# Hybrid transformer block: two attention layers, top-k indexer, routed experts

A Trainium2 kernel in raw Bass, and a series of changes to it. Each change is traced through the code, then its result is given.

The kernel loads the tokens, runs a first attention layer, a routed feed-forward layer, a top-k sparse attention layer and a second feed-forward layer, with every engine programmed separately inside one `nc.Block()`. Outside the main loop, the `Banks` object hands out the eight PSUM banks in rotation; `ready` counts fills by the tensor engine and `freed` counts reads by the scalar or vector engine. The sparse attention is a `Fori` over the batch whose body walks 32 units of (indexer head group, query tile), and each engine works on different units at fixed lags. In that loop banks 0 and 1 hold indexer products, 2 and 3 row-maximum scores, 4 and 5 transposed scores, 6 outputs, and 7 transposed maxima and outputs. Counting semaphores such as `ld_ready`, `mx_ready`, `mx_read`, `ft_ready` and `o_ready` order producers, consumers and buffer reuse.

## The inputs

The reference program's inputs, by name, type and shape:

~~~text
L0_attn_a_x: float32 [2, 1024, 128]
L0_attn_a_W_q: float32 [1024, 128]
L0_attn_a_W_k: float32 [1024, 128]
L0_attn_a_W_v: float32 [1024, 128]
L0_attn_a_W_o: float32 [128, 1024]
L0_attn_b_W_Iq: float32 [128, 128]
L0_attn_b_W_Ik: float32 [128, 128]
L0_attn_b_W_Iw: float32 [4, 128]
L0_attn_b_gate_bias: float32 [4]
L0_attn_b_head_importance_bias: float32 [16]
L0_attn_b_W_q: float32 [128, 128]
L0_attn_b_W_k: float32 [128, 128]
L0_attn_b_W_v: float32 [128, 128]
L0_attn_b_W_gv: float32 [128, 128]
L0_attn_b_W_go: float32 [128, 128]
L0_attn_b_W_o: float32 [128, 128]
L0_ffn_router_w: float32 [8, 128]
L0_ffn_W1: float32 [8, 128, 512]
L0_ffn_b1: float32 [8, 512]
L0_ffn_W2: float32 [8, 512, 128]
L0_ffn_b2: float32 [8, 128]
~~~

## The kernel

This version passes the check below. Parts that the changes do not touch are left out, as marked.

~~~python
from contextlib import ExitStack
import concourse.bass as bass
import numpy as np
from concourse import mybir
F32 = mybir.dt.float32
BF16 = mybir.dt.bfloat16
I32 = mybir.dt.int32
ALU = mybir.AluOpType
ACT = mybir.ActivationFunctionType
AX_X = mybir.AxisListType.X
P = 128
BATCH, SEQ, D = 2, 1024, 128
TOKENS = BATCH * SEQ
TILES = TOKENS // P
QT = SEQ // P
GROUPS = TILES // 4
LN_EPS = 1e-5
HEADS_A, DK_A = 16, 64
CHUNKS_A = HEADS_A * DK_A // P
HEADS, HD = 16, 8
IDX_HEADS, D_IDX = 4, 32
HPI = HEADS // IDX_HEADS
TOP_ROUNDS = 32 // 8
SINK = 4
ROPE_BASE = 1250
PAIRS = BATCH * IDX_HEADS
SPLITS = 6
Q_PART = [0, 1, 2, 0, 1, 0]
K_PART = [0, 0, 0, 1, 1, 2]
M_ROWS = 2
STACK = M_ROWS + SPLITS * HD
VW = HD + 1
MASKED = -1.0e30
TAKEN = -3.0e38
FUTURE = -2.0e38
FLOOR = -1.0e38
SINK_KEY = 3.0e38
EXPERTS, FF = 8, 512
FC = FF // P
HALF = TILES // 2
CAP = 320
SLOTS = TOKENS + (EXPERTS - 1) * CAP
EROWS = 2 * P
EREST = CAP - EROWS
ORDER = [0, 2, 4, 6, 7, 5, 3, 1]
UNITS = [(hi, qt) for hi in range(IDX_HEADS) for qt in ORDER]
NU = len(UNITS)
def max_items(qt):
    w = P * (qt + 1)
    if w <= 256:
        n = 512 // w
        n = min(n, HPI)
        return [(h, n, 0, w) for h in range(0, HPI, n)]
    return [(h, 1, c, min(512, w - c)) for h in range(HPI) for c in range(0, w, 512)]
MX_BASE = [0]
KB_BASE = [0]
for _s, _qt in UNITS:
    MX_BASE.append(MX_BASE[-1] + len(max_items(_qt)))
    KB_BASE.append(KB_BASE[-1] + _qt + 1)
AHEAD = 2
LAG_BIAS, LAG_MAX, LAG_PV, LAG_OUT = 1, 2, 3, 4
SLOTS8 = 2 * TOP_ROUNDS
def share(items, slots, r):
    return items[len(items) * r // slots:len(items) * (r + 1) // slots] if 0 <= r < slots else []
EGROUPS = [(0, 512 * g, [P] * 4) for g in range(4)] + [
    (e, TOKENS + (e - 1) * CAP, [P, P, EREST]) for e in range(1, EXPERTS)]
EGROUPS = EGROUPS[4:] + EGROUPS[:4]
ETILE = []
_n = 0
for _g in EGROUPS:
    ETILE.append(_n)
    _n += len(_g[2])
GTILES = _n
ROPES = [(o, c) for b in range(BATCH) for o in range(2) for c in (2 * b, 2 * b + 1)]
class Banks:
    def __init__(self, ready, freed):
        self.ready, self.freed = ready, freed
        self.index, self.engine, self.nth, self.count = {}, [], [], {"act": 0, "dve": 0}
    def add(self, key, engine):
        self.index[key] = len(self.engine)
        self.engine.append(engine)
        self.count[engine] += 1
        self.nth.append(self.count[engine])
    def fill(self, pe, key):
        n = self.index[key]
        if n >= 8:
            pe.wait_ge(self.freed[self.engine[n - 8]], self.nth[n - 8])
        return n % 8
    def read(self, engine, key):
        n = self.index[key]
        engine.wait_ge(self.ready, n + 1)
        return n % 8
def hybrid_block(nc, x, Wq_a, Wk_a, Wv_a, Wo_a, W_Iq, W_Ik, gate_bias, W_q, W_k, W_v, W_gv, W_go, W_o,
                 router_w, W1, b1, W2, b2, rope_cos, rope_sin, out):
    with ExitStack() as ctx:
        def sb(name, shape, dt=F32):
            return ctx.enter_context(nc.sbuf_tensor(name, shape, dt))
        def sem(name):
            return ctx.enter_context(nc.semaphore(name))
        def dram(name, shape, dt=F32):
            return nc.dram_tensor(name, shape, dt, kind="Internal").ap()
        PS = ctx.enter_context(nc.psum_tensor("PS", [P, 8, 512], F32))
# ... lines 103 to 111 left out
        X = sb("X", [P, TILES, D])
        XN = sb("XN", [P, TILES, D])
        XNT = sb("XNT", [P, TOKENS])
# ... lines 115 to 131 left out
        G = sb("G", [P, BATCH, P])
        M = sb("M", [P, BATCH, P])
# ... lines 134 to 137 left out
        XG = arena[:, 0:GTILES * D].rearrange("p (j d) -> p j d", d=D)
        XGT = [arena[:, 4736 + 512 * i:4736 + 512 * (i + 1)] for i in range(2)]
        H = [arena[:, 5760 + 2048 * i:5760 + 2048 * (i + 1)].rearrange("p (f n) -> p f n", f=FC) for i in range(2)]
        KR = arena[:, 9856:9856 + 2048]
        ABOVE = [arena[:, 11904 + 512 * i:11904 + 512 * (i + 1)].bitcast(BF16) for i in range(3)]
        TIED = [arena[:, 13440 + 64 * i:13440 + 64 * (i + 1)].bitcast(BF16) for i in range(2)]
        EXPK = [arena[:, 1024 * i:1024 * (i + 1)] for i in range(2)]
        KEY = [arena[:, 2048 + 1024 * i:2048 + 1024 * (i + 1)] for i in range(3)]
        PROB = [arena[:, 5120 + 512 * i:5120 + 512 * (i + 1)] for i in range(4)]
        BIAS = [arena[:, 7168 + 512 * i:7168 + 512 * (i + 1)].bitcast(BF16) for i in range(4)]
        KS = [arena[:, 9216 + 1024 * i:9216 + 1024 * (i + 1)].bitcast(BF16)
              .rearrange("p (a n) -> p a n", a=2) for i in range(2)]
        QSw = [arena[:, 11264 + 2048 * i:11264 + 2048 * (i + 1)] for i in range(2)]
        QS = [v.bitcast(BF16).rearrange("p (a b n) -> p a b n", a=2, b=2) for v in QSw]
        IQ = [big[0:2 * D_IDX, 1, 1024 * i:1024 * (i + 1)] for i in range(2)]
        IK = [big[0:2 * D_IDX, 2, 1024 * i:1024 * (i + 1)] for i in range(2)]
        OT = [sb(f"OT{i}", [P, P]) for i in range(2)]
        VA = [sb(f"VA{i}", [P, QT * HPI * VW]) for i in range(2)]
        OST = [sb(f"OST{i}", [P, QT, HPI * HD]) for i in range(IDX_HEADS)]
        VALL = sb("VALL", [P, PAIRS, QT, HPI, VW])
        OALL = XNT[:, :].rearrange("p (n t c) -> p n t c", n=PAIRS, t=QT)
        GO = big[:, 0, :].rearrange("p (t d) -> p t d", d=D)
        SG = [sb(f"SG{i}", [P, D]) for i in range(2)]
        rcos = arena[:, 0:1024]
        rsin = arena[:, 1024:2048]
# ... lines 163 to 173 left out
        r8b = sb("r8b", [P, TILES, EXPERTS])
        ex = sb("ex", [P, TILES, EXPERTS])
        og = sb("og", [P, 2, TILES, EXPERTS])
        r1 = sb("r1", [P, 8, TILES])
        skey = sb("skey", [P, TILES])
        cs = sb("cs", [P, 2, EXPERTS])
        ovr = sb("ovr", [P, EXPERTS])
        ovp = sb("ovp", [P, EXPERTS])
        pos = sb("pos", [P, TILES], I32)
        XS = dram("XS", [SLOTS, D])
        YS = dram("YS", [SLOTS, D])
        qk_parts = dram("qk_parts", [2, 3, P, TOKENS], BF16)
        idx_qk = dram("idx_qk", [2, BATCH, P, SEQ])
        x_loaded = sem("x_loaded")
        wa_loaded = [sem(f"wa_loaded{i}") for i in range(4)]
        small_loaded = sem("small_loaded")
        experts_loaded = sem("experts_loaded")
        consts_set = sem("consts_set")
        pool_step = sem("pool_step")
# ... lines 193 to 225 left out
        LOOP_SEMS = [ld_ready, expk_ready, nexp_ready, key_ready, top_step, bias_ready, mx_ready, mx_read, mh_ready,
# ... lines 227 to 231 left out
        PREP = ["woT0", "woT1"] + [f"AT{i}" for i in range(4)] + [f"C{i}" for i in range(4)]
        for k in PREP:
            bk.add(k, "act")
        def plan_xt(k):
            for g in range(GROUPS):
                bk.add(("xT", k, g), "act")
        def plan_residual(k):
            for g in range(GROUPS):
                bk.add(("res", k, g), "dve")
# ... lines 241 to 276 left out
        LOOP_START = len(bk.engine)
# ... lines 278 to 282 left out
        Y_STORES = 16 * sum(1 + (rows[-1] < P) for _, _, rows in EGROUPS)
        LN_AT = {0: 0, 1: 1, 2: 2, 4: 3}
        block = ctx.enter_context(nc.Block())
        stacks = dram("stacks", [BATCH, 2, IDX_HEADS, 2, 2, HD, SPLITS, SEQ], BF16)
        stacks_by_row = stacks.rearrange("b o n a c d s t -> b o (n a c d) s t")
        stacks_by_head = stacks.rearrange("b o n a c d s t -> b o n c (d s) a t")
        idx_by_pair = dram("idx_by_pair", [2, PAIRS, D_IDX, SEQ])
        STACK_RUNS = [[(0, 3, 0), (3, 2, 0), (5, 1, 0)], [(0, 3, 0), (3, 2, 1), (5, 1, 2)]]
        VALLf = VALL[:, :, :, :, :].rearrange("p n t h v -> p (n t h v)")
        def stage_pair(sp, s, b, hi):
            n = IDX_HEADS * b + hi
            for o, dst in ((0, IQ[s]), (1, IK[s])):
                for half in range(2):
                    sp.dma_start(dst[D_IDX * half:D_IDX * (half + 1), :],
                                 idx_by_pair[o, bass.ds(n, 1)].rearrange("n d t -> (n d) t")).then_inc(staged_idx[s], 16)
            for par in range(2):
                r = 64 * par
                for o, dst in ((0, QS[s][:, :, par, :]), (1, KS[s])):
                    src = stacks_by_head[bass.ds(b, 1), o, hi, par].rearrange("b r a t -> (b r) a t")
                    sp.dma_start(dst[r + M_ROWS:r + STACK, :, :], src).then_inc(staged_qkv[s], 16)
                sp.dma_start(QS[s][r:r + M_ROWS, :, par, :], QS[s][r:r + M_ROWS, :, 1 - par, :]).then_inc(staged_qkv[s], 16)
            nv = QT * HPI * VW
            sp.dma_start(VA[s][:, :], VALLf[:, bass.ds(nv * n, nv)]).then_inc(staged_qkv[s], 16)
        IDX_DMAS, QKV_DMAS = 4, 7
        @block.sync
        def _(sp):
            xt = x.rearrange("b (t p) d -> p (b t) d", p=P)
            sp.dma_start(X[:, 0:8, :], xt[:, 0:8, :]).then_inc(x_loaded, 16)
            sp.dma_start(X[:, 8:16, :], xt[:, 8:16, :]).then_inc(x_loaded, 16)
            sp.dma_start(wa[3].rearrange("p c d -> p (c d)"), Wo_a).then_inc(wa_loaded[3], 16)
            for i, w in enumerate((Wq_a, Wk_a, Wv_a)):
                sp.dma_start(wa[i], w.rearrange("(c p) d -> p c d", p=P)).then_inc(wa_loaded[i], 16)
            for i, w in enumerate((W_Iq, W_Ik, W_q, W_k, W_v, W_gv, W_go, W_o)):
# ... lines 316 to 329 left out
            def ffn_io(f):
# ... lines 331 to 338 left out
                for g, (e, s0, rows) in enumerate(EGROUPS):
                    j, full = ETILE[g], sum(r == P for r in rows)
                    sp.wait_ge(y_ready, len(EGROUPS) * f + g + 1)
                    sp.dma_start(YS[s0:s0 + full * P, :].rearrange("(j p) d -> p j d", p=P), XG[:, j:j + full, :]
                                 ).then_inc(y_stored, 16)
# ... lines 344 to 350 left out
            for o in range(2):
                sp.wait_ge(idx_ready, GROUPS * (o + 1))
                for b in range(BATCH):
                    sp.dma_start(idx_by_pair[o, b * IDX_HEADS:(b + 1) * IDX_HEADS].rearrange("n d t -> (n d) t"),
                                 big[:, o, b * SEQ:(b + 1) * SEQ]).then_inc(idx_stored, 16)
            for i, (o, c) in enumerate(ROPES):
                t0 = (c % 2) * 512
                sp.wait_ge(parts_ready, i + 1)
                for s0, n, part in STACK_RUNS[o]:
                    src = parts[i % 3][:, part:part + n, :]
                    if n > 1 and o == 1:
                        src = parts[i % 3][:, part:part + 1, :].to_broadcast([P, n, 512])
                    sp.dma_start(stacks_by_row[c // 2, o][:, s0:s0 + n, t0:t0 + 512], src).then_inc(parts_stored[i], 16)
                if i == len(ROPES) // 2 - 1:
                    sp.wait_ge(idx_stored, 16 * 4)
                    sp.wait_ge(v_ready, TILES)
                    sp.wait_ge(stack_ready, 1)
                    for k in range(i + 1):
                        sp.wait_ge(parts_stored[k], 16 * len(STACK_RUNS[0]))
                    stage_pair(sp, 0, 0, 0)
            for k in range(len(ROPES) // 2, len(ROPES)):
                sp.wait_ge(parts_stored[k], 16 * len(STACK_RUNS[0]))
            def iteration(it, last):
                n0 = IDX_HEADS * it
# ... lines 375 to 399 left out
        def _(pool):
            steps = [0]
            def step(ins):
                steps[0] += 1
                ins.then_inc(pool_step, 1)
            def settle():
                pool.wait_ge(pool_step, steps[0])
# ... lines 407 to 452 left out
                step(pool.memset(KS[s][0:M_ROWS, :, :], 1.0))
                step(pool.memset(KS[s][64:64 + M_ROWS, :, :], 1.0))
            settle()
            pool.sem_inc(stack_ready, 1)
            for i in range(len(ROPES)):
                pool.wait_ge(part1_ready, i + 1)
                pool.tensor_tensor(parts[i % 3][:, 2, :], rsum[i % 3], parts[i % 3][:, 1, :], ALU.subtract
                                   ).then_inc(parts_ready, 1)
            pool.wait_ge(parts_ready, len(ROPES))
            for i in range(len(ROPES) - 3, len(ROPES)):
                pool.wait_ge(parts_stored[i], 48)
            with pool.Fori(0, BATCH) as it:
                def key(j):
                    hi, qt = UNITS[j]
                    w = P * (qt + 1)
                    kv = KEY[j % 3]
                    pool.wait_ge(nexp_ready, j + 1)
                    if j >= 3:
                        pool.wait_ge(bias_ready, j - 2)
                    pool.tensor_scalar(kv[:, 0:w], EXPK[j % 2][:, 0:w], FLOOR, 1.0, ALU.max, ALU.subtract
                                       ).then_inc(key_step, 1)
                    pool.wait_ge(key_step, 3 * j + 1)
                    pool.affine_select(out=kv[:, w - P:w], in_=kv[:, w - P:w], pattern=[[-1, P]], compare_op=ALU.is_ge,
                                       fill=FUTURE, base=0, channel_multiplier=1).then_inc(key_step, 1)
                    pool.wait_ge(key_step, 3 * j + 2)
                    pool.memset(kv[:, 0:SINK], SINK_KEY).then_inc(key_step, 1)
                    pool.wait_ge(key_step, 3 * j + 3)
                    pool.sem_inc(key_ready, 1)
# ... lines 481 to 505 left out
        def _(act):
            def deviations(k):
                act.wait_ge(var_ready, k + 1)
                if k == 0:
                    act.wait_ge(consts_set, 1)
                act.activation(std[:, :], meanvar[:, :, 1], ACT.Sqrt, bias=eps[:, 0:1]).then_inc(std_ready, 1)
# ... lines 512 to 515 left out
            for j, name in enumerate(("AT", "C")):
                for i in range(4):
                    k = bk.read(act, f"{name}{i}")
                    act.copy(big[:, j, 512 * i:512 * i + 512], PS[:, k, :]).then_inc(act_freed, 1)
            def transposed(k, norm=True):
                if norm:
                    deviations(LN_AT[k])
                if k == 3:
                    act.wait_ge(xn_ready, TILES * (k + 1))
                for g in range(GROUPS):
                    b = bk.read(act, ("xT", k, g))
                    act.copy(XNT[:, 512 * g:512 * g + 512], PS[:, b, :]).then_inc(act_freed, 1)
            transposed(0, False)
            for b in range(BATCH):
                k = bk.read(act, ("G", b))
                act.copy(G[:, b, :], PS[:, k, 0:P]).then_inc(act_freed, 1)
                for i in range(4):
                    k = bk.read(act, ("U", b, i))
                    if b == 1 and i == 0:
                        act.wait_ge(ps_ready, bk.index[("M", 0)] + 1)
                    act.copy(big[:, 2, 512 * i:512 * i + 512], PS[:, k, :]).then_inc(act_freed, 1)
                k = bk.read(act, ("M", b))
                act.mul(M[:, b, :], PS[:, k, 0:P], DK_A ** -0.5).then_inc(act_freed, 1)
            def values_and_gates():
                act.wait_ge(idx_stored, 64)
                for t in range(TILES):
                    k = bk.read(act, ("vg", t))
                    act.activation(GO[:, t, :], PS[:, k, 256:384], ACT.Sigmoid).then_inc(sg_ready, 1)
                    if t >= 2:
                        act.wait_ge(v_ready, t - 1)
                    act.activation(SG[t % 2][:, :], PS[:, k, 128:256], ACT.Sigmoid).then_inc(sg_ready, 1)
            def ffn(f):
# ... lines 548 to 554 left out
                for g, (e, s0, rows) in enumerate(EGROUPS):
                    n = sum(rows)
                    for c in range(1, FC, 2):
                        k = bk.read(act, ("h", f, g, c))
                        if g >= 2:
                            act.wait_ge(ps_ready, bk.index[("y", f, g - 2)] + 1)
                        act.activation(H[g % 2][:, c, 0:n], PS[:, k, 0:n], ACT.Relu,
                                       bias=b1T[:, FC * e + c:FC * e + c + 1]).then_inc(act_freed, 1)
# ... lines 563 to 567 left out
                    if rows[-1] < P:
                        act.copy(XG[0:rows[-1], j + full, :], y[0:rows[-1], full, :]).then_inc(h_ready, 1)
                    h_count[0] += 1 + (rows[-1] < P)
                    act.wait_ge(h_ready, h_count[0])
# ... lines 572 to 597 left out
            for o in range(2):
                for c in range(GROUPS):
                    k = bk.read(act, ("idx", o, c))
                    act.copy(big[:, o, 512 * c:512 * c + 512], PS[:, k, :]).then_inc(idx_ready, 1)
                    act.wait_ge(idx_ready, GROUPS * o + c + 1)
                    act.sem_inc(act_freed, 1)
            for i in range(len(ROPES) + 1):
                if i < len(ROPES):
                    act.wait_ge(rsum_ready, i + 1)
                    if i >= 3:
                        act.wait_ge(parts_stored[i - 3], 16 * len(STACK_RUNS[0]))
                    act.copy(parts[i % 3][:, 0, :], rsum[i % 3]).then_inc(part0_ready, 1)
                if i >= 1:
                    act.wait_ge(rest_ready, i)
                    act.copy(parts[(i - 1) % 3][:, 1, :], rsum[(i - 1) % 3]).then_inc(part1_ready, 1)
                if i == len(ROPES) // 2 - 1:
                    values_and_gates()
            act.wait_ge(dve_freed, loop_free["dve"])
            with act.Fori(0, BATCH) as it:
                def expk(j):
                    hi, qt = UNITS[j]
                    w = P * (qt + 1)
                    act.wait_ge(ld_ready, j + 1)
                    if j >= 2:
                        act.wait_ge(key_ready, j - 1)
                    act.activation(EXPK[j % 2][:, 0:w].rearrange("p (a n) -> p a n", a=2), PS[:, 0:2, 0:w // 2],
                                   ACT.Exp, bias=neg_gb[:, hi:hi + 1], scale=-1.0).then_inc(expk_ready, 1)
                def negate(j):
                    w = P * (UNITS[j][1] + 1)
                    act.wait_ge(expk_ready, j + 1)
                    act.mul(EXPK[j % 2][:, 0:w], EXPK[j % 2][:, 0:w], -1.0).then_inc(nexp_ready, 1)
                def prob(j, kb):
                    n = KB_BASE[j] + kb
                    act.wait_ge(st_ready, n + 1)
                    if n >= 4:
                        act.wait_ge(pv_step, HPI * (n - 3))
                    act.activation(PROB[n % 4], PS[:, 4 + n % 2, :], ACT.Exp, scale=HD ** -0.5).then_inc(prob_ready, 1)
                def take_output(j):
                    act.wait_ge(pv_step, HPI * KB_BASE[j + 1])
                    if j >= 2:
                        act.wait_ge(ft_ready, j - 1)
                    act.copy(OT[j % 2][:, :], PS[:, 6, 0:P]).then_inc(ot_ready, 1)
                def mrows(j):
                    hi, qt = UNITS[j]
                    act.wait_ge(mt_ready, j + 1)
                    mt = PS[:, 7, 0:P].bitcast(BF16).rearrange("p (a q) -> p a q", a=2)
                    for par in range(2):
                        r = 64 * par
                        act.copy(QS[hi % 2][r:r + M_ROWS, :, par, qt * P:(qt + 1) * P], mt[r:r + M_ROWS, :, :]
                                 ).then_inc(mrow_ready, 1)
# ... lines 648 to 673 left out
        def _(pe):
            def mm(out_, lhsT, rhs, start=True, stop=True):
                return pe.matmul(out_, lhsT, rhs, start=start, stop=stop, skip_group_check=True)
            pe.wait_ge(consts_set, 1)
# ... lines 678 to 685 left out
            for name in ("AT", "C"):
                if name == "C":
                    pe.wait_ge(act_freed, bk.nth[bk.index["woT1"]])
                for i in range(4):
                    par, c0 = i // 2, 4 * (i % 2)
# ... lines 691 to 696 left out
            def transposes(k):
                for g in range(GROUPS):
                    pe.wait_ge(xn_ready, TILES * k + 4 * g + 4)
                    b = bk.fill(pe, ("xT", k, g))
                    for a in range(4):
                        ins = pe.transpose(PS[:, b, P * a:P * a + P], XN[:, 4 * g + a, :], ident[:, :])
                    ins.then_inc(ps_ready, 1)
            def after_act(key):
                pe.wait_ge(act_freed, bk.nth[bk.index[key]])
            def after_dve(key):
                pe.wait_ge(dve_freed, bk.nth[bk.index[key]])
            transposes(0)
            for b in range(BATCH):
# ... lines 710 to 714 left out
                for i in range(4):
                    k = bk.fill(pe, ("U", b, i))
                    mm(PS[:, k, :], G[:, b, :], big[:, 0, 512 * i:512 * i + 512]).then_inc(ps_ready, 1)
                after_act(("U", b, 3))
                k = bk.fill(pe, ("M", b))
# ... lines 720 to 731 left out
            def ffn(f, k_ln):
# ... lines 733 to 738 left out
                k = bk.fill(pe, ("counts", f))
                mm(PS[:, k, 0:2 * P], ones[:, :], og[:, :, :, :].rearrange("p a t e -> p (a t e)")).then_inc(ps_ready, 1)
                pe.wait_ge(skey_ready, f + 1)
                for g in range(GROUPS):
# ... lines 743 to 747 left out
                for half in range(2):
                    k = bk.fill(pe, ("rank", f, half))
                    for j in range(TILES):
# ... lines 751 to 756 left out
                        if j // HALF == half:
                            m = (2 * f + half) * HALF + j % HALF
                            pe.wait_ge(tied_ready, m + 1)
                            t = j % HALF
                            mm(PS[:, k, t:t + 1], TIED[m % 2], ones_b[:, :], False, False).then_inc(tied_read, 1)
                    pe.wait_ge(above_read, (2 * f + half + 1) * TILES)
                    pe.wait_ge(tied_read, (2 * f + half + 1) * HALF)
                    pe.sem_inc(ps_ready, 1)
                if f == 0:
                    pe.wait_ge(experts_loaded, 32)
                def gx(g):
                    e, s0, rows = EGROUPS[g]
                    pe.wait_ge(group_loaded[g], 16 * (1 + (rows[-1] < P)) * (f + 1))
                    k = bk.fill(pe, ("gx", f, g))
                    for a, r in enumerate(rows):
                        ins = pe.transpose(PS[:, k, P * a:P * a + r], XG[0:r, ETILE[g] + a, :], ident[0:r, 0:r])
                    ins.then_inc(ps_ready, 1)
                gx(0)
                for g, (e, s0, rows) in enumerate(EGROUPS):
                    n = sum(rows)
                    after_dve(("gx", f, g))
                    for c in range(FC):
                        k = bk.fill(pe, ("h", f, g, c))
                        mm(PS[:, k, 0:n], W1s[:, e, P * c:P * c + P], XGT[g % 2][:, 0:n]).then_inc(ps_ready, 1)
                    if g + 1 < len(EGROUPS):
                        gx(g + 1)
# ... lines 783 to 799 left out
            pe.transpose(PS[:, k, 64:64 + EXPERTS * FC], b1r[:, :], ident[0:EXPERTS * FC, 0:EXPERTS * FC])
            mm(PS[:, k, 128:128 + PAIRS], ones[0:1, :], gbr[:, :]).then_inc(ps_ready, 1)
            transposes(1)
            ffn(0, 1)
            transposes(2)
            for o in range(2):
                for c in range(GROUPS):
                    after_act(("xT", 2, c))
                    k = bk.fill(pe, ("idx", o, c))
                    mm(PS[:, k, :], wbT[:, o, :], XNT[:, 512 * c:512 * c + 512]).then_inc(ps_ready, 1)
            for i, (o, c) in enumerate(ROPES):
                for name, w in (("rope", wbT[:, 2 + o, :]), ("ropesw", wswT[:, o, :])):
                    k = bk.fill(pe, (name, o, c))
                    mm(PS[:, k, :], w, XNT[:, 512 * c:512 * c + 512]).then_inc(ps_ready, 1)
                if i == len(ROPES) // 2 - 1:
                    for t in range(TILES):
                        k = bk.fill(pe, ("vg", t))
                        mm(PS[:, k, 0:384], XNT[:, P * t:P * t + P], wbT[:, 4:7, :]).then_inc(ps_ready, 1)
            pe.wait_ge(act_freed, loop_free["act"])
            pe.wait_ge(dve_freed, loop_free["dve"])
            pe.wait_ge(stack_ready, 1)
            mm(PS[:, 6, 0:P], mh[0][:, 0, :], mh[0][:, 1, :])
            with pe.Fori(0, BATCH) as it:
                def loads(hi):
                    return 2 * it + (hi // 2 + 1)
                def indexer(j):
                    hi, qt = UNITS[j]
                    s = hi % 2
                    if j % QT == 0:
                        pe.wait_ge(staged_idx[s], 16 * IDX_DMAS * loads(hi))
                    if j >= 1:
                        pe.wait_ge(expk_ready, j)
                    n = P * (qt + 1) // 2
                    for half in range(2):
                        rows = slice(D_IDX * half, D_IDX * (half + 1))
                        ins = mm(PS[:, half, 0:n], IQ[s][rows, qt * P:(qt + 1) * P], IK[s][rows, n * half:n * (half + 1)])
                    ins.then_inc(ld_ready, 1)
                def maximum(j, i, h0, nh, c, w):
                    hi, qt = UNITS[j]
                    q0 = qt * P
                    n = MX_BASE[j] + i
                    if i == 0:
                        pe.wait_ge(bias_ready, j + 1)
                        if j % QT == 0:
                            pe.wait_ge(staged_qkv[hi % 2], 16 * QKV_DMAS * loads(hi))
                    if n >= 2:
                        pe.wait_ge(mx_read, n - 1)
                    for h in range(h0, h0 + nh):
                        o_ = PS[:, 2 + n % 2, (h - h0) * w:(h - h0 + 1) * w]
                        mm(o_, ident_b[:, :], BIAS[j % 4][:, c:c + w], True, False)
                        ins = mm(o_, QS[hi % 2][:, h // 2, h % 2, q0:q0 + P], KS[hi % 2][:, h // 2, c:c + w], False, True)
                    ins.then_inc(mx_ready, 1)
                def max_rows(j):
                    pe.wait_ge(mh_ready, 2 * (j + 1))
                    if j >= 2:
                        pe.wait_ge(o_ready, j - 1)
                    mt = PS[:, 7, 0:P].bitcast(BF16).rearrange("p (a q) -> p a q", a=2)
                    for a in range(2):
                        ins = pe.transpose(mt[:, a, :], mh[j % 2][:, a, :], ident_b[:, :])
                    ins.then_inc(mt_ready, 1)
                def scores(j, kb):
                    hi, qt = UNITS[j]
                    q0 = qt * P
                    if kb == 0:
                        pe.wait_ge(mrow_ready, 2 * (j + 1))
                    n = KB_BASE[j] + kb
                    if n >= 2:
                        pe.wait_ge(prob_ready, n - 1)
                    bank = 4 + n % 2
                    mm(PS[:, bank, :], BIAS[j % 4][:, kb * P:(kb + 1) * P],
                       ident4_b[:, :, :].rearrange("p a q -> p (a q)"), True, False)
                    for a in range(2):
                        ins = mm(PS[:, bank, 256 * a:256 * a + 256], KS[hi % 2][:, a, kb * P:(kb + 1) * P],
                                 QS[hi % 2][:, a, :, q0:q0 + P], False, True)
                    ins.then_inc(st_ready, 1)
                def values(j, kb):
                    hi, qt = UNITS[j]
                    n = KB_BASE[j] + kb
                    if kb == 0 and j >= 1:
                        pe.wait_ge(ot_ready, j)
                    pe.wait_ge(prob_ready, n + 1)
                    for h in range(HPI):
                        v0 = (kb * HPI + h) * VW
                        mm(PS[32 * h:32 * h + VW, 6, 0:P], VA[hi % 2][:, v0:v0 + VW], PROB[n % 4][:, P * h:P * h + P],
                           kb == 0, kb == qt).then_inc(pv_step, 1)
                def finish(j):
                    pe.wait_ge(ot_ready, j + 1)
                    pe.wait_ge(mrow_ready, 2 * min(j + 2, NU))
                    if j >= 1:
                        pe.wait_ge(o_ready, j)
                    pe.transpose(PS[:, 7, 128:256], OT[j % 2][:, :], ident[:, :]).then_inc(ft_ready, 1)
                for j in range(-AHEAD, NU + LAG_OUT):
                    m, u = j - LAG_MAX, j - LAG_PV
                    items = list(enumerate(max_items(UNITS[m][1]))) if 0 <= m < NU else []
                    blocks = range(UNITS[u][1] + 1) if 0 <= u < NU else range(0)
                    for r in range(SLOTS8):
                        for i, item in share(items, 6, r):
                            maximum(m, i, *item)
                        for kb in share(blocks, SLOTS8, r):
                            scores(u, kb)
                            if kb >= 2:
                                values(u, kb - 2)
                        if r == 2 and 0 <= j - LAG_OUT:
                            finish(j - LAG_OUT)
                        if r == 3 and j + AHEAD < NU:
                            indexer(j + AHEAD)
                    for kb in blocks[-2:]:
                        values(u, kb)
                    if items:
                        max_rows(m)
                pe.wait_ge(ft_ready, NU)
                pe.wait_ge(expk_ready, NU)
                pe.wait_ge(mx_read, MX_BASE[NU])
# ... lines 913 to 927 left out
        def _(dve):
            steps = [0]
            def step(ins):
                steps[0] += 1
                ins.then_inc(dve_step, 1)
            def settle():
                dve.wait_ge(dve_step, steps[0])
            def do(ins):
                step(ins)
                settle()
# ... lines 938 to 952 left out
            def residual(k):
                for g in range(GROUPS):
                    b = bk.read(dve, ("res", k, g))
                    xs = X[:, 4 * g:4 * g + 4, :]
                    dve.tensor_tensor(xs, PS[:, b, :].rearrange("p (a d) -> p a d", d=D), xs, ALU.add).then_inc(dve_freed, 1)
                dve.wait_ge(dve_freed, bk.nth[bk.index[("res", k, GROUPS - 1)]])
            def over_tiles(v):
                return v.unsqueeze(1).to_broadcast([P, TILES, EXPERTS])
            def over_experts(v):
                return v.unsqueeze(2).to_broadcast([P, TILES, EXPERTS])
            def pick(dst, table):
                do(dve.tensor_tensor(r8b[:, :, :], og[:, 0, :, :], table, ALU.mult))
                do(dve.tensor_reduce(dst, r8b[:, :, :], AX_X, ALU.add))
            def ffn(f):
                k = bk.read(dve, ("logits", f))
                dve.tensor_copy(lg[:, :, :], PS[:, k, 0:P].rearrange("p (t e) -> p t e", e=EXPERTS)).then_inc(dve_freed, 1)
                dve.wait_ge(dve_freed, bk.nth[bk.index[("logits", f)]])
                best, e_m8, prob, pw, rin, dropped, base, over = (r1[:, i, :] for i in range(8))
                do(dve.tensor_reduce(best, lg[:, :, :], AX_X, ALU.max))
# ... lines 972 to 980 left out
                do(dve.reciprocal(prob, prob))
                dve.sem_inc(onehot_ready, 1)
                pick(pw, over_tiles(pow16[:, :]))
                do(dve.tensor_tensor(skey[:, :], prob, pw, ALU.mult))
                dve.sem_inc(skey_ready, 1)
                k = bk.read(dve, ("counts", f))
                dve.tensor_reduce(cs[:, :, :], PS[:, k, 0:2 * P].rearrange("p (a t e) -> p a e t", a=2, e=EXPERTS),
                                  AX_X, ALU.add).then_inc(dve_freed, 1)
                suffix, diff = pw, over
                dve.wait_ge(dve_freed, bk.nth[bk.index[("counts", f)]])
                pick(suffix, over_tiles(cs[:, 1, :]))
                do(dve.tensor_scalar(ovr[:, :], cs[:, 0, :], -float(CAP), 0.0, ALU.add, ALU.max))
                do(dve.memset(ovp[:, 0:1], 0.0))
                do(dve.tensor_scalar(ovp[:, 1:2], cs[:, 0, 0:1], -float(CAP), None, ALU.add))
                for e in range(2, EXPERTS):
                    do(dve.tensor_tensor(ovp[:, e:e + 1], ovp[:, e - 1:e], ovr[:, e - 1:e], ALU.add))
                pick(base, over_tiles(slot_base[:, :]))
                pick(over, over_tiles(ovp[:, :]))
                do(dve.tensor_tensor(diff, over, base, ALU.subtract))
                for half in range(2):
                    c0 = HALF * P * half
                    for j in range(TILES):
# ... lines 1003 to 1005 left out
                        if j < 2:
                            dve.wait_ge(act_freed, bk.nth[bk.index[("keyrow", f, 2 * half + 1)]])
                        own = skey[:, j:j + 1]
                        cut = min(max(P * (j + 1) - c0, 0), HALF * P)
# ... lines 1010 to 1030 left out
                for g in range(-1, len(EGROUPS)):
                    if g >= 0:
                        e, s0, rows = EGROUPS[g]
                        n = sum(rows)
                        for c in range(0, FC, 2):
                            k = bk.read(dve, ("h", f, g, c))
                            if g >= 2:
                                dve.wait_ge(ps_ready, bk.index[("y", f, g - 2)] + 1)
                            dve.tensor_scalar(H[g % 2][:, c, 0:n], PS[:, k, 0:n], b1T[:, FC * e + c:FC * e + c + 1], 0.0,
                                              ALU.add, ALU.max).then_inc(dve_freed, 1)
                    if g + 1 < len(EGROUPS):
                        n = sum(EGROUPS[g + 1][2])
                        k = bk.read(dve, ("gx", f, g + 1))
                        dve.tensor_copy(XGT[(g + 1) % 2][:, 0:n], PS[:, k, 0:n]).then_inc(dve_freed, 1)
                dve.wait_ge(gathered, 16 * TILES * (f + 1))
                for g in range(GROUPS):
# ... lines 1047 to 1061 left out
            def rotate(i):
# ... lines 1063 to 1066 left out
                k = bk.read(dve, ("rope", o, c))
                dve.tensor_tensor(rsum[i % 3], PS[:, k, :], rcos[:, cols], ALU.mult).then_inc(dve_freed, 1)
                k = bk.read(dve, ("ropesw", o, c))
                if i:
                    dve.wait_ge(rsum_ready, i)
                dve.tensor_tensor(rtmp, PS[:, k, :], rsin[:, cols], ALU.mult).then_inc(dve_freed, 1)
                dve.wait_ge(dve_freed, bk.nth[bk.index[("ropesw", o, c)]])
                dve.tensor_tensor(rsum[i % 3], rsum[i % 3], rtmp, ALU.add).then_inc(rsum_ready, 1)
            def values_and_gates():
# ... lines 1076 to 1096 left out
            with dve.Fori(0, BATCH) as it:
                def top(j, r):
                    hi, qt = UNITS[j]
                    kv = KEY[j % 3][:, 0:P * (qt + 1)]
                    if r == 0:
                        dve.wait_ge(key_ready, j + 1)
                    n = 2 * TOP_ROUNDS * j + r
                    if n:
                        dve.wait_ge(top_step, n)
                    if r % 2 == 0:
                        dve.max(top8[:, :], kv).then_inc(top_step, 1)
                    else:
                        dve.match_replace(kv, top8[:, :], kv, TAKEN).then_inc(top_step, 1)
                def row_max(j, i, h0, nh, c, w):
                    n = MX_BASE[j] + i
                    dve.wait_ge(mx_ready, n + 1)
                    if i == 0 and j >= 1:
                        dve.wait_ge(mx_step, 3 * j)
                    dve.tensor_reduce(mx[:, c // 512, h0:h0 + nh],
                                      PS[:, 2 + n % 2, 0:nh * w].rearrange("p (h k) -> p h k", h=nh),
                                      AX_X, ALU.max, negate=True).then_inc(mx_read, 1)
                def max_parts(j, part):
                    hl = mh[j % 2][:, :, :].rearrange("p a (b c) -> p a b c", b=2)
                    nm = negm[:, :].rearrange("p (a b) -> p a b", a=2)
                    if part == 0:
                        dve.wait_ge(mx_read, MX_BASE[j + 1])
                        if P * (UNITS[j][1] + 1) > 512:
                            ins = dve.tensor_tensor(negm[:, :], mx[:, 0, :], mx[:, 1, :], ALU.min)
                        else:
                            ins = dve.tensor_copy(negm[:, :], mx[:, 0, :])
                        ins.then_inc(mx_step, 1)
                        return
                    dve.wait_ge(mx_step, 3 * j + part)
                    if part == 1:
                        if j >= 2:
                            dve.wait_ge(mt_ready, j - 1)
                        dve.tensor_copy(hl[:, :, :, 0], nm).then_inc(mx_step, 1)
                    else:
                        dve.tensor_tensor(hl[:, :, :, 1], nm, hl[:, :, :, 0], ALU.subtract).then_inc(mx_step, 1)
                        dve.wait_ge(mx_step, 3 * j + 3)
                        dve.sem_inc(mh_ready, 2)
                def outputs(j, part):
                    hi, qt = UNITS[j]
                    ft = PS[:, 7, 128:256].rearrange("p (h c) -> p h c", h=HPI)
                    if part == 0:
                        dve.wait_ge(ft_ready, j + 1)
                        if j:
                            dve.wait_ge(o_ready, j)
                        dve.reciprocal(rden[:, :], ft[:, :, HD]).then_inc(fin_step, 1)
                    else:
                        dve.wait_ge(fin_step, j + 1)
                        dve.tensor_tensor(OST[hi][:, qt, :].rearrange("p (h d) -> p h d", h=HPI), ft[:, :, 0:HD],
                                          rden[:, :].unsqueeze(2).to_broadcast([P, HPI, HD]), ALU.mult).then_inc(o_ready, 1)
                for j in range(NU + LAG_OUT):
                    m = j - LAG_MAX
                    items = list(enumerate(max_items(UNITS[m][1]))) if 0 <= m < NU else []
                    for r in range(SLOTS8):
                        if r == SLOTS8 - 1 and items:
                            max_parts(m, 0)
                        if j < NU:
                            top(j, r)
                        if r in (4, 5) and j >= LAG_OUT:
                            outputs(j - LAG_OUT, r - 4)
                        for i, item in share(items, 6, r):
                            row_max(m, i, *item)
                    if items:
                        max_parts(m, 1)
                        max_parts(m, 2)
                dve.wait_ge(o_ready, NU)
                dve.sem_inc(iter_done, 1)
                dve.wait_ge(iter_go, it + 1)
                dve.sem_inc(iter_seen, 1)
            dve.wait_ge(sg_ready, 2 * TILES)
# ... lines 1170 to 1177 left out
_INS = ['L0_attn_a_x', 'L0_attn_a_W_q', 'L0_attn_a_W_k', 'L0_attn_a_W_v', 'L0_attn_a_W_o', 'L0_attn_b_W_Iq',
        'L0_attn_b_W_Ik', 'L0_attn_b_gate_bias', 'L0_attn_b_W_q', 'L0_attn_b_W_k', 'L0_attn_b_W_v', 'L0_attn_b_W_gv',
        'L0_attn_b_W_go', 'L0_attn_b_W_o', 'L0_ffn_router_w', 'L0_ffn_W1', 'L0_ffn_b1', 'L0_ffn_W2', 'L0_ffn_b2']
def rope_tables():
    inv_freq = (1.0 / np.float32(ROPE_BASE) ** (np.arange(0, HD, 2, dtype=np.float32) / np.float32(HD))).astype(np.float32)
    freqs = np.outer(np.arange(SEQ, dtype=np.float32), inv_freq).astype(np.float32)
    angle = np.concatenate((freqs, freqs), axis=-1)[:, ::2]
    cos = np.repeat(np.cos(angle).astype(np.float32), 2, axis=1)
    sin = np.repeat(np.sin(angle).astype(np.float32), 2, axis=1) * np.tile(np.float32([-1, 1]), HD // 2)
    return (np.ascontiguousarray(np.tile(cos, (1, HEADS)).T), np.ascontiguousarray(np.tile(sin, (1, HEADS)).T.astype(np.float32)))
def kernel(**inputs):
# ... lines 1189 to 1193 left out
    for name in _INS:
        a = np.ascontiguousarray(inputs[name])
        arrays[f"in_{name}_dram"] = a
        args.append(nc.dram_tensor(f"in_{name}_dram", a.shape, _mybir.dt.from_np(a.dtype), kind="ExternalInput").ap())
    for name, a in zip(("rope_cos", "rope_sin"), rope_tables()):
        arrays[f"in_{name}_dram"] = a
        args.append(nc.dram_tensor(f"in_{name}_dram", a.shape, _mybir.dt.from_np(a.dtype), kind="ExternalInput").ap())
    args.append(nc.dram_tensor("out_0_dram", (BATCH, SEQ, D), F32, kind="ExternalOutput").ap())
# ... lines 1202 to 1205 left out
~~~

## The check

Each version is built for the chip and then run in the instruction-level simulator with its race detector on. The run must end, and the outputs must be finite and agree with the reference within bounds. A version can fail by a data race (a PSUM bank conflict among them), a semaphore race, a deadlock, NaN or inf, wrong values, a read of memory that it has not written, or a refusal by the build. The simulator fills memory that was never written with NaN and refuses most reads of bytes that still belong to an earlier tile.

## Change 1, to the kernel above

This one passes the check and is taken as given; some later changes start from it.

~~~diff
--- before.py
+++ after.py
@@ -149,8 +149,8 @@
               .rearrange("p (a n) -> p a n", a=2) for i in range(2)]
         QSw = [arena[:, 11264 + 2048 * i:11264 + 2048 * (i + 1)] for i in range(2)]
         QS = [v.bitcast(BF16).rearrange("p (a b n) -> p a b n", a=2, b=2) for v in QSw]
-        IQ = [big[0:2 * D_IDX, 1, 1024 * i:1024 * (i + 1)] for i in range(2)]
-        IK = [big[0:2 * D_IDX, 2, 1024 * i:1024 * (i + 1)] for i in range(2)]
+        IQ = [big[0:D_IDX, 1, 1024 * i:1024 * (i + 1)] for i in range(2)]
+        IK = [big[0:D_IDX, 2, 1024 * i:1024 * (i + 1)] for i in range(2)]
         OT = [sb(f"OT{i}", [P, P]) for i in range(2)]
         VA = [sb(f"VA{i}", [P, QT * HPI * VW]) for i in range(2)]
         OST = [sb(f"OST{i}", [P, QT, HPI * HD]) for i in range(IDX_HEADS)]
@@ -292,9 +292,7 @@
         def stage_pair(sp, s, b, hi):
             n = IDX_HEADS * b + hi
             for o, dst in ((0, IQ[s]), (1, IK[s])):
-                for half in range(2):
-                    sp.dma_start(dst[D_IDX * half:D_IDX * (half + 1), :],
-                                 idx_by_pair[o, bass.ds(n, 1)].rearrange("n d t -> (n d) t")).then_inc(staged_idx[s], 16)
+                sp.dma_start(dst, idx_by_pair[o, bass.ds(n, 1)].rearrange("n d t -> (n d) t")).then_inc(staged_idx[s], 16)
             for par in range(2):
                 r = 64 * par
                 for o, dst in ((0, QS[s][:, :, par, :]), (1, KS[s])):
@@ -303,7 +301,7 @@
                 sp.dma_start(QS[s][r:r + M_ROWS, :, par, :], QS[s][r:r + M_ROWS, :, 1 - par, :]).then_inc(staged_qkv[s], 16)
             nv = QT * HPI * VW
             sp.dma_start(VA[s][:, :], VALLf[:, bass.ds(nv * n, nv)]).then_inc(staged_qkv[s], 16)
-        IDX_DMAS, QKV_DMAS = 4, 7
+        IDX_DMAS, QKV_DMAS = 2, 7
         @block.sync
         def _(sp):
             xt = x.rearrange("b (t p) d -> p (b t) d", p=P)
@@ -620,7 +618,7 @@
                     act.wait_ge(ld_ready, j + 1)
                     if j >= 2:
                         act.wait_ge(key_ready, j - 1)
-                    act.activation(EXPK[j % 2][:, 0:w].rearrange("p (a n) -> p a n", a=2), PS[:, 0:2, 0:w // 2],
+                    act.activation(EXPK[j % 2][:, 0:w], PS[:, 0:2, :].rearrange("p a n -> p (a n)")[:, 0:w],
                                    ACT.Exp, bias=neg_gb[:, hi:hi + 1], scale=-1.0).then_inc(expk_ready, 1)
                 def negate(j):
                     w = P * (UNITS[j][1] + 1)
@@ -829,10 +827,10 @@
                         pe.wait_ge(staged_idx[s], 16 * IDX_DMAS * loads(hi))
                     if j >= 1:
                         pe.wait_ge(expk_ready, j)
-                    n = P * (qt + 1) // 2
-                    for half in range(2):
-                        rows = slice(D_IDX * half, D_IDX * (half + 1))
-                        ins = mm(PS[:, half, 0:n], IQ[s][rows, qt * P:(qt + 1) * P], IK[s][rows, n * half:n * (half + 1)])
+                    w = P * (qt + 1)
+                    for c in range(0, w, 512):
+                        n = min(512, w - c)
+                        ins = mm(PS[:, c // 512, 0:n], IQ[s][:, qt * P:(qt + 1) * P], IK[s][:, c:c + n])
                     ins.then_inc(ld_ready, 1)
                 def maximum(j, i, h0, nh, c, w):
                     hi, qt = UNITS[j]
@@ -889,18 +887,18 @@
                         pe.wait_ge(o_ready, j)
                     pe.transpose(PS[:, 7, 128:256], OT[j % 2][:, :], ident[:, :]).then_inc(ft_ready, 1)
                 for j in range(-AHEAD, NU + LAG_OUT):
+                    if 0 <= j - LAG_OUT:
+                        finish(j - LAG_OUT)
                     m, u = j - LAG_MAX, j - LAG_PV
                     items = list(enumerate(max_items(UNITS[m][1]))) if 0 <= m < NU else []
                     blocks = range(UNITS[u][1] + 1) if 0 <= u < NU else range(0)
                     for r in range(SLOTS8):
-                        for i, item in share(items, 6, r):
+                        for i, item in share(items, 5, r):
                             maximum(m, i, *item)
                         for kb in share(blocks, SLOTS8, r):
                             scores(u, kb)
                             if kb >= 2:
                                 values(u, kb - 2)
-                        if r == 2 and 0 <= j - LAG_OUT:
-                            finish(j - LAG_OUT)
                         if r == 3 and j + AHEAD < NU:
                             indexer(j + AHEAD)
                     for kb in blocks[-2:]:
@@ -1155,9 +1153,9 @@
                             max_parts(m, 0)
                         if j < NU:
                             top(j, r)
-                        if r in (4, 5) and j >= LAG_OUT:
-                            outputs(j - LAG_OUT, r - 4)
-                        for i, item in share(items, 6, r):
+                        if r in (3, 4) and j >= LAG_OUT:
+                            outputs(j - LAG_OUT, r - 3)
+                        for i, item in share(items, 5, r - 2) if r >= 2 else []:
                             row_max(m, i, *item)
                     if items:
                         max_parts(m, 1)
~~~

## Change 2, on top of change 1

~~~diff
--- before.py
+++ after.py
@@ -61,7 +61,7 @@
 LAG_BIAS, LAG_MAX, LAG_PV, LAG_OUT = 1, 2, 3, 4
 SLOTS8 = 2 * TOP_ROUNDS
 def share(items, slots, r):
-    return items[len(items) * r // slots:len(items) * (r + 1) // slots] if 0 <= r < slots else []
+    return items[len(items) * r // slots:len(items) * (r + 1) // slots] if r < slots else []
 EGROUPS = [(0, 512 * g, [P] * 4) for g in range(4)] + [
     (e, TOKENS + (e - 1) * CAP, [P, P, EREST]) for e in range(1, EXPERTS)]
 EGROUPS = EGROUPS[4:] + EGROUPS[:4]
@@ -893,7 +893,7 @@
                     items = list(enumerate(max_items(UNITS[m][1]))) if 0 <= m < NU else []
                     blocks = range(UNITS[u][1] + 1) if 0 <= u < NU else range(0)
                     for r in range(SLOTS8):
-                        for i, item in share(items, 5, r):
+                        for i, item in share(items, 6, r):
                             maximum(m, i, *item)
                         for kb in share(blocks, SLOTS8, r):
                             scores(u, kb)
~~~

The change removes the lower bound on `r` in `share` and spreads the tensor engine's `maximum` calls over six slots, while `row_max` keeps five slots starting at `r == 2`. Two things are to be checked: whether every call of `share` passes a nonnegative `r`, and whether `maximum` and `row_max` still cover the same items in the same order without a circular wait on `mx_ready` and `mx_read`.

The printed calls are `share(items, 6, r)` and `share(blocks, SLOTS8, r)` with `r` from 0 to 7, and `share(items, 5, r - 2) if r >= 2 else []`, evaluated only for arguments 0 to 5. Argument 5 fails `r < slots`. None is negative.

Both engines enumerate `max_items(UNITS[m][1])`, and each slice starts where the previous one ended. Eight items fall as 1, 1, 2, 1, 1, 2 on PE slots 0 to 5 and as 1, 2, 1, 2, 2 on DVE slots 2 to 6: same items, same order.

`maximum` number `n` waits for `mx_read` at `n - 1`; `row_max` waits for `mx_ready` at `n + 1`. DVE's other waits reach `indexer(j)`, from PE iteration `j - 2`, and `finish(j - 4)`, at the top of iteration `j`, both ahead of these items. `indexer(j + 2)` leads through `expk(j + 1)` and `key(j - 1)` to `bias_ready` at `j - 3`, which PE already waited for in `maximum(j - 4)`. No circle passes through a pending item.

Verdict: it passes the check.

Result: the version passed the check.

## Change 3, on top of change 2

~~~diff
--- before.py
+++ after.py
@@ -893,12 +893,14 @@
                     items = list(enumerate(max_items(UNITS[m][1]))) if 0 <= m < NU else []
                     blocks = range(UNITS[u][1] + 1) if 0 <= u < NU else range(0)
                     for r in range(SLOTS8):
-                        for i, item in share(items, 6, r):
+                        for i, item in share(items, 5, r):
                             maximum(m, i, *item)
                         for kb in share(blocks, SLOTS8, r):
                             scores(u, kb)
                             if kb >= 2:
                                 values(u, kb - 2)
+                        if r == 2 and 0 <= j - LAG_OUT:
+                            finish(j - LAG_OUT)
                         if r == 3 and j + AHEAD < NU:
                             indexer(j + AHEAD)
                     for kb in blocks[-2:]:
@@ -1153,9 +1155,9 @@
                             max_parts(m, 0)
                         if j < NU:
                             top(j, r)
-                        if r in (3, 4) and j >= LAG_OUT:
-                            outputs(j - LAG_OUT, r - 3)
-                        for i, item in share(items, 5, r - 2) if r >= 2 else []:
+                        if r in (4, 5) and j >= LAG_OUT:
+                            outputs(j - LAG_OUT, r - 4)
+                        for i, item in share(items, 6, r):
                             row_max(m, i, *item)
                     if items:
                         max_parts(m, 1)
~~~

The change spreads `maximum` over five slots and `row_max` over six from slot zero, moves `outputs` to slots 4 and 5, and adds a `finish` call at `r == 2`. Two things are to be checked: whether `ft_ready` rises exactly once per unit, as its waiters count it, and whether `maximum` and `row_max` handle the same items in order without a circular wait.

The version it starts from calls `finish(j - LAG_OUT)` at the top of PE's loop, and that call stays. The diff adds another at `r == 2`, so each unit raises `ft_ready` twice, while `outputs` waits for `j + 1`. Before unit 4 the count is 8, and its wait for 5 orders neither of the two transposes of unit 4.

What still orders DVE is `mx_ready`. Before slot 4, DVE reads items below `len * 4 // 6`; PE issues items from `len * 3 // 5` on after the second `finish`. For units 0 to 3 the unit two ahead has 8 items, so DVE has waited for item 4, issued in slot 3. For unit 4 it is unit 6, `qt` 3, with 4 items: both bounds are 2. DVE has waited only for items 0 and 1, both before the second `finish(4)`.

That transpose can write bank 7 while `dve.reciprocal(rden[:, :], ft[:, :, HD])` reads it. The Trainium skill's PSUM page calls such a pair a collision. `maximum` and `row_max` themselves still cover equal items in order.

Verdict: it fails with a data race.

Result: the version failed with a data race.

~~~text
PsumBankConflict: PSUM bank conflict (core 0): DVE READ(PS) and the earlier PE WRITE(PS) both use PSUM bank 7, partitions 0-31, and nothing orders them: the earlier instruction is PE instruction #1077 and engine DVE is only synchronized with PE instructions through #1073. Two engines may not access one 2048-byte PSUM bank within the same 32-partition quadrant at the same time, reads included and whether or not their bytes overlap (here partitions 0-127 on PE and 0-127 on DVE): the bank is one single-ported RAM per partition and the hardware does not arbitrate. On trn2 the NEFF runs to completion and NRT reports TRAINIUM_NC_ERROR_TYPE_PSUM_COLLISION (NRT_EXEC_COMPLETED_WITH_ERR, code 1004), a colliding read can return corrupted data and a colliding Activation or DVE write is mostly dropped; measured for every pairing of a PE write, an Activation read or write and a DVE read or write in one block, clean across quadrants and across banks. Order the two with a semaphore wait, or put them on different banks. (neuron-cc's scheduler fences such pairs, in a pass concourse does not run; Tile serializes the accesses to each PSUM bank.)
[cut]
~~~

## Change 4, on top of change 1

~~~diff
--- before.py
+++ after.py
@@ -61,7 +61,7 @@
 LAG_BIAS, LAG_MAX, LAG_PV, LAG_OUT = 1, 2, 3, 4
 SLOTS8 = 2 * TOP_ROUNDS
 def share(items, slots, r):
-    return items[len(items) * r // slots:len(items) * (r + 1) // slots] if 0 <= r < slots else []
+    return items[len(items) * r // slots:len(items) * (r + 1) // slots] if r < slots else []
 EGROUPS = [(0, 512 * g, [P] * 4) for g in range(4)] + [
     (e, TOKENS + (e - 1) * CAP, [P, P, EREST]) for e in range(1, EXPERTS)]
 EGROUPS = EGROUPS[4:] + EGROUPS[:4]
@@ -985,7 +985,6 @@
                 dve.tensor_reduce(cs[:, :, :], PS[:, k, 0:2 * P].rearrange("p (a t e) -> p a e t", a=2, e=EXPERTS),
                                   AX_X, ALU.add).then_inc(dve_freed, 1)
                 suffix, diff = pw, over
-                dve.wait_ge(dve_freed, bk.nth[bk.index[("counts", f)]])
                 pick(suffix, over_tiles(cs[:, 1, :]))
                 do(dve.tensor_scalar(ovr[:, :], cs[:, 0, :], -float(CAP), 0.0, ALU.add, ALU.max))
                 do(dve.memset(ovp[:, 0:1], 0.0))
~~~

The change removes the lower bound on `r` in `share` and deletes the vector engine's wait on `dve_freed` after the reduction that writes `cs` in `ffn`. Two things are to be checked: whether every call of `share` passes a nonnegative `r`, and whether the write of `cs` is complete before `pick(suffix, over_tiles(cs[:, 1, :]))` and the instructions after it read `cs`.

The printed calls of `share` pass `r` from `range(SLOTS8)`, 0 to 7, or `r - 2` under `if r >= 2`, so the dropped bound changes none of them.

In `ffn`, `dve.tensor_reduce(cs[:, :, :], ...)` sums 256 PSUM columns into 16 values per partition and carries `.then_inc(dve_freed, 1)`. The deleted line was the wait for that increment. Next comes `pick(suffix, over_tiles(cs[:, 1, :]))`, whose first instruction multiplies `og[:, 0, :, :]` by 8 of those 16 values. `do` attaches `dve_step` to the multiply and calls `settle` only after it is issued; the previous `settle` followed the `skey` product, ahead of the reduction. `dve_step` never counts the reduction.

So the multiply follows the write of `cs` on the same queue with no semaphore between them. The Trainium skill's VectorE page says the drain between two vector instructions is not a data-visibility fence and does not make a same-engine read after write safe. The first read of `cs` is an unordered read, and on a chip it can return stale counts.

Verdict: it fails with a data race.

Result: the version failed with a data race.

~~~text
RaceCondition: Single-core race (core 0)
READ(cs) without proper synchronization with prior op WRITE(cs) which is DVE instruction #117, but this READ is only synchronized with DVE instructions through #116.
Prior Instruction I-6796 : DVE TensorReduce wait:S[ps_ready]>=39 out=[dt.float32@cs_set:[[16, 128], [1, 16]]] in=[dt.float32@PS_set+3072:[[4096, 128], [128, 2], [1, 8], [8, 16]]] op=AluOpType.add axis=AxisListType.X  update:S[dve_freed]++1
Current Instruction I-6797 : DVE TensorTensor out=[dt.float32@r8b_set:[[128, 128], [1, 128]]] in=[dt.float32@og_set:[[256, 128], [1, 128]], dt.float32@cs_set+8:[[16, 128], [0, 16], [1, 8]]] op=AluOpType.mult  update:S[dve_step]++1
~~~
